# A change to a kernel

A Trainium2 kernel in raw Bass. Each change is traced through the code before it is run; then its result is given, and at the end why.

## The inputs

From the reference program:

~~~python
kernel_name = 'mk_prb_d1_jaxref_r4_5bc7a8'
_drawn_inputs = setup_inputs
def setup_inputs(seed: int=0):
    np.random.seed(seed)
    _w = jnp.asarray
    def _L0_attn_setup():
        import jax, jax.numpy as jnp
        import numpy as np
        D_MODEL = 256
        N_HEADS = 16
        D_HEAD = D_MODEL // N_HEADS
        WIN = 64
        NEG_INF = -1e+30
        def _band_mask(nb: int):
            ti = jnp.arange(WIN)[:, None]
            tj = jnp.arange(2 * WIN)[None, :]
            base = (tj >= ti + 1) & (tj <= ti + WIN)
            first = base & (tj >= WIN)
            rest = jnp.broadcast_to(base, (nb - 1, WIN, 2 * WIN))
            return jnp.concatenate([first[None], rest], axis=0)
        key = jax.random.key(seed)
        k1, k2, k3 = jax.random.split(key, 3)
        B, L = (4, 1024)
        x = jax.random.normal(k1, (B, L, D_MODEL), dtype=jnp.float32)
        w_qkv = jax.random.normal(k2, (D_MODEL, 3 * D_MODEL), dtype=jnp.float32) * (1.0 / np.sqrt(D_MODEL))
        w_out = jax.random.normal(k3, (D_MODEL, D_MODEL), dtype=jnp.float32) * (1.0 / np.sqrt(D_MODEL))
        return {'x': x, 'w_qkv': w_qkv, 'w_out': w_out}
    _L0_attn_in = _L0_attn_setup()
    def _L0_ffn_setup():
        import jax, jax.numpy as jnp
        import numpy as np
        E = 8
        K = 2
        CAP_FACTOR = 1.0
        key = jax.random.key(seed)
        k0, k1, k2, k3 = jax.random.split(key, 4)
        B, S, M, H = (4, 512, 256, 1024)
        x = jax.random.normal(k0, (B, S, M), jnp.float32)
        wg = jax.random.normal(k1, (M, E), jnp.float32) * 0.02
        w1 = jax.random.normal(k2, (E, M, H), jnp.float32) * 0.02
        b1 = jnp.zeros((E, H), jnp.float32)
        w2 = jax.random.normal(k3, (E, H, M), jnp.float32) * 0.02
        b2 = jnp.zeros((E, M), jnp.float32)
        return {'x': x, 'wg': wg, 'w1': w1, 'b1': b1, 'w2': w2, 'b2': b2}
    _L0_ffn_in = _L0_ffn_setup()
    _d = {'L0_attn_x': _L0_attn_in['x'], 'L0_attn_w_qkv': _L0_attn_in['w_qkv'], 'L0_attn_w_out': _L0_attn_in['w_out'], 'L0_ffn_wg': _L0_ffn_in['wg'], 'L0_ffn_w1': _L0_ffn_in['w1'], 'L0_ffn_b1': _L0_ffn_in['b1'], 'L0_ffn_w2': _L0_ffn_in['w2'], 'L0_ffn_b2': _L0_ffn_in['b2']}
    _x0 = _d['L0_attn_x']
    _d['L0_attn_x'] = jax.random.normal(jax.random.fold_in(jax.random.key(seed), 1), (4, 1024, 256), dtype=_x0.dtype)
    del _x0
    return _d
def setup_inputs(seed=0):
    import zlib
    import numpy as np
    out = dict(_drawn_inputs(seed))
    spreads = {'L0_ffn_b1': (0.0, 0.1), 'L0_ffn_b2': (0.0, 0.1)}
    factors = {}
    for name, (base, spread) in spreads.items():
        noise = np.random.default_rng([zlib.crc32(name.encode()), seed]).standard_normal(out[name].shape)
        drawn = base * np.exp(spread * noise) if base else spread * noise
        out[name] = jnp.asarray(drawn.astype(out[name].dtype))
    for name, factor in factors.items():
        out[name] = (out[name] * factor).astype(out[name].dtype)
    return out
~~~

## The kernel

This version passes the check below. Parts that the changes do not touch are left out, as marked.

~~~python
import concourse.bass as bass
from concourse import mybir
from contextlib import ExitStack
fp32 = mybir.dt.float32
fp32r = mybir.dt.float32r
bf16 = mybir.dt.bfloat16
u32 = mybir.dt.uint32
i32 = mybir.dt.int32
ALU = mybir.AluOpType
ACT = mybir.ActivationFunctionType
AX = mybir.AxisListType
P = 128
B, L, D = 4, 1024, 256
N = B * L
KD = D // P
NT = N // P
E, K, H = 8, 2, 1024
CAP = K * N // E
HC = H // P
ST = CAP // P
HALF = CAP // 2
NH, DH, WIN = 16, 16, 64
# ... lines 23 to 28 left out
def alone(eng, sem, value):
    eng.wait_ge(sem, value)
    eng.sem_inc(Mem.passed, 1)
def split_products(pe, out, pairs, n_start=True, n_stop=True):
    last, n = None, 3 * len(pairs)
# ... lines 34 to 39 left out
def norm_phase(nc, m, x, xn_dram, wg, w_qkv, w_out, b1, b2):
    G, C = 4, 4
    TURNS = NT // (G * C)
    ctx = ExitStack()
    with ctx:
        sb = lambda n, s, d: ctx.enter_context(nc.sbuf_tensor(n, s, d))
        sem = lambda n: ctx.enter_context(nc.semaphore(n))
        ps = lambda n: ctx.enter_context(nc.psum_tensor(n, [P, 512], fp32))
        each = lambda n: [sem(f"{n}{c}") for c in range(C)]
        xin = [sb(f"n_xin{c}", [P, G, D], fp32) for c in range(C)]
        xnb = [sb(f"n_xn{c}", [P, G, D], fp32) for c in range(C)]
        stats = sb("n_stats", [P, C, G, 6], fp32)
        total, gap, spread, gap2, mean, var, std, rstd = (
            sb(f"n_{n}", [P, C, G], fp32) for n in ("total", "gap", "spread", "gap2", "mean", "var", "std", "rstd"))
        eps = sb("n_eps", [P, 1], fp32)
# ... lines 55 to 62 stand in the diff
        x_in, norm_done, xn_out = each("n_x_in"), each("n_norm_done"), each("n_xn_out")
        wg_in, w_in = sem("n_wg_in"), sem("n_w_in")
        consts, made, chain = sem("n_consts"), sem("n_made"), sem("n_chain")
# ... lines 66 to 72 stand in the diff
        TD = KD * C
        def xn_free(eng, i, c):
            eng.wait_ge(xn_out[c], 16 * (i + 1))
            eng.wait_ge(t_done, i * TD + KD * (c + 1))
        def normalise(eng, c, tiles):
            for j in tiles:
                eng.tensor_scalar(xnb[c][:, j, :], xin[c][:, j, :], mean[:, c, j:j + 1], rstd[:, c, j:j + 1],
                                  ALU.subtract, ALU.mult).then_inc(norm_done[c], 1)
        @block.sync
        def _(sp):
            for c in range(C):
                sp.dma_start(xin[c][:, :, :], xv[:, c * G:(c + 1) * G, :]).then_inc(x_in[c], 16)
            for i in range(TURNS):
                for c in range(C):
                    sp.wait_ge(norm_done[c], G * (i + 1))
                    t = (i * C + c) * G
                    if i + 1 < TURNS:
                        sp.dma_start(xin[c][:, :, :], xv[:, t + C * G:t + (C + 1) * G, :]).then_inc(x_in[c], 16)
                    sp.dma_start(xnv[:, t:t + G, :], xnb[c][:, :, :]).then_inc(xn_out[c], 16)
            for c in range(C):
                sp.wait_ge(xn_out[c], 16 * (TURNS + 1))
        @block.gpsimd
        def _(pool):
            pool.memset(m.eye[:, :], 0.0).then_inc(made, 1)
            pool.wait_ge(made, 1)
            pool.affine_select(out=m.eye[:, :], in_=m.eye[:, :], compare_op=ALU.not_equal, fill=1.0,
                               base=0, pattern=[[-1, P]], channel_multiplier=1).then_inc(consts, 1)
            for c in range(C):
                pool.sem_inc(xn_out[c], 16)
            with pool.Fori(0, TURNS) as i:
                for c in range(C):
                    xn_free(pool, i, c)
                    alone(pool, rstd_done, i * C + c + 1)
                    normalise(pool, c, (G - 1,))
            pool.memset(m.mask[:, :, :], 0.0).then_inc(made, 1)
            n = 2
            for sign in (1, -1):
                pool.wait_ge(made, n)
                for first in range(2):
                    for s in range(2):
                        part = m.mask[s * WIN:(s + 1) * WIN, first, :]
                        pool.affine_select(out=part, in_=part, compare_op=ALU.is_ge, fill=NEG,
                                           base=-1 if sign == 1 else WIN, pattern=[[sign, 2 * WIN]],
                                           channel_multiplier=-sign).then_inc(made, 1)
                        n += 1
            pool.wait_ge(made, n)
            pool.memset(m.mask[:, 1, 0:WIN], NEG)
        @block.vector
        def _(dve):
            LINKS = 3 * C
# ... lines 123 to 125 left out
            def statistics(i, c):
# ... lines 127 to 133 left out
                dve.tensor_tensor(gap[:, c, :], even(1), even(4), ALU.subtract)
                link(dve.tensor_tensor(spread[:, c, :], even(2), even(5), ALU.add), n + 2)
                dve.tensor_scalar(mean[:, c, :], total[:, c, :], 0.5, None, ALU.mult)
                link(dve.scalar_tensor_tensor(gap2[:, c, :], gap[:, c, :], 0.25, gap[:, c, :], ALU.mult, ALU.mult),
                     n + 3)
                dve.scalar_tensor_tensor(var[:, c, :], spread[:, c, :], 1.0 / D, gap2[:, c, :], ALU.mult, ALU.add)\
                    .then_inc(var_done, 1)
            def finish(i, c):
                dve.wait_ge(std_done, i * C + c + 1)
                dve.reciprocal(rstd[:, c, :], std[:, c, :]).then_inc(rstd_done, 1)
                xn_free(dve, i, c)
                dve.wait_ge(rstd_done, i * C + c + 1)
                normalise(dve, c, range(G - 1))
            dve.memset(eps[:, :], EPS).then_inc(consts, 1)
            dve.memset(psL[:, :], 0.0).then_inc(consts, 1)
            with dve.Fori(0, TURNS) as i:
                for c in range(C):
                    statistics(i, c)
# ... lines 152 to 168 stand in the diff
            act.sem_inc(lT_copied, 1)
            act.sem_inc(l_copied, 1)
            act.wait_ge(consts, 3)
            def roots(i, c):
                act.wait_ge(var_done, i * C + c + 1)
                act.activation(std[:, c, :], var[:, c, :], ACT.Sqrt, bias=eps[:, 0:1]).then_inc(std_done, 1)
            with act.Fori(0, TURNS) as i:
                roots(i, 0)
                for c in range(C):
                    if c + 1 < C:
                        roots(i, c + 1)
                    if c == 0:
                        act.wait_ge(lT_done, i + 1)
                    for k in range(KD):
                        act.wait_ge(t_done, (i + 1) * TD + c * KD + k + 1)
                        act.activation(xT[:, c, k, :], psT[c % 2 * 2 + k][:, :], ACT.Copy).then_inc(xT_done, 1)
                act.wait_ge(lT_done, i + 2)
                act.activation(lT[:, :], psL[:, :], ACT.Copy).then_inc(lT_copied, 1)
                act.wait_ge(l_done, i + 1)
# ... lines 188 to 196 stand in the diff
            pe.sem_inc(lT_done, 1)
            pe.wait_ge(consts, 3)
            pe.wait_ge(wg_in, 16)
            with pe.Fori(0, TURNS) as i:
                for c in range(C):
                    pe.wait_ge(norm_done[c], G * (i + 1))
                    pe.wait_ge(xT_done, i * TD + KD * (c + 1))
                    for k in range(KD):
                        for j in range(G):
                            last = pe.transpose(psT[c % 2 * 2 + k][:, j * P:(j + 1) * P],
                                                xnb[c][:, j, k * P:(k + 1) * P], m.eye[:, :])
                        last.then_inc(t_done, 1)
                pe.wait_ge(xT_done, 4 + (i + 1) * TD)
                pe.wait_ge(lT_copied, i + 1)
                for k in range(KD):
                    for c in range(C):
                        last = pe.matmul(psL[32 * c:32 * c + E, :], wgs[:, k, :], xT[:, c, k, :],
                                         start=(k == 0), stop=(k == KD - 1))
                last.then_inc(lT_done, 1)
                pe.wait_ge(lT_copied, i + 2)
                pe.wait_ge(l_copied, i + 1)
                for j in range(G):
                    last = pe.transpose(psX[:, j * P:(j + 1) * P], lT[:, j * P:(j + 1) * P], m.eye[:, :])
# ... lines 220 to 226 stand in the diff
        sb = lambda n, s, d: ctx.enter_context(nc.sbuf_tensor(n, s, d))
        sem = lambda n: ctx.enter_context(nc.semaphore(n))
        ps = lambda n: ctx.enter_context(nc.psum_tensor(n, [P, 512], fp32))
        t8 = lambda n: sb(n, [P, NT, E], fp32)
        tc = lambda n, d=fp32: sb(n, [P, C], d)
        shifted, ex, score, tmp, tmp2, oh = t8("r_sh"), t8("r_ex"), t8("r_sc"), t8("r_t"), t8("r_t2"), t8("r_oh")
        red = sb("r_red", [P, NT], fp32)
        topv = sb("r_topv", [P, K, NT], fp32)
        den = sb("r_den", [P, NT], fp32)
        OH = sb("r_OH", [P, E, C], fp32)
        OHb = sb("r_OHb", [P, E, C], bf16)
        cum = sb("r_cum", [P, E, C], fp32)
        pos8 = sb("r_pos8", [P, E, C], fp32)
# ... lines 240 to 257 stand in the diff
        chain = sem("r_chain")
        sh_done = sem("r_sh_done")
        ex_done = sem("r_ex_done")
# ... lines 261 to 269 stand in the diff
            pool.memset(ones[:, :], 1.0).then_inc(consts, 1)
            pool.memset(ones_c[:, :], 1.0).then_inc(consts, 1)
            pool.wait_ge(consts, 3)
            pool.affine_select(out=tri[:, :], in_=ones[:, :], compare_op=ALU.is_gt, fill=0.0, base=0,
                               pattern=[[1, P]], channel_multiplier=-1).then_inc(consts, 1)
            it = dict(allow_small_or_imprecise_dtypes=True)
            pool.iota(iota_e[:, :], pattern=[[1, E]], base=0, channel_multiplier=0, **it).then_inc(consts, 1)
            pool.iota(iota_e8[:, :], pattern=[[1, E]], base=-E, channel_multiplier=0, **it).then_inc(consts, 1)
# ... lines 278 to 287 stand in the diff
            pe.wait_ge(oh_done, 1)
# ... lines 289 to 301 stand in the diff
            count = [0]
            def link(ins):
                count[0] += 1
                ins.then_inc(chain, 1)
                dve.wait_ge(chain, count[0])
            tokb = lambda t: t.unsqueeze(2).broadcast_to([P, NT, E])
            expb = lambda t: t.unsqueeze(1).broadcast_to([P, NT, E])
            link(dve.tensor_reduce(red[:, :], m.logits[:, :, :], AX.X, ALU.max))
            dve.tensor_tensor(shifted[:, :, :], m.logits[:, :, :], tokb(red[:, :]), ALU.subtract).then_inc(sh_done, 1)
# ... lines 311 to 313 left out
            link(dve.tensor_tensor(score[:, :, :], ex[:, :, :], tokb(red[:, :]), ALU.mult))
            dve.wait_ge(consts, 9)
            for k in range(K):
                link(dve.tensor_reduce(topv[:, k, :], score[:, :, :], AX.X, ALU.max))
                link(dve.tensor_tensor(tmp[:, :, :], score[:, :, :], tokb(topv[:, k, :]), ALU.is_equal))
                link(dve.tensor_tensor(tmp2[:, :, :], tmp[:, :, :], expb(iota_e8[:, :]), ALU.mult))
                link(dve.tensor_reduce(red[:, :], tmp2[:, :, :], AX.X, ALU.min))
                link(dve.tensor_tensor(oh[:, :, :], expb(iota_e8[:, :]), tokb(red[:, :]), ALU.is_equal))
                link(dve.tensor_copy(OH[:, :, k * NT:(k + 1) * NT].rearrange("p e t -> p t e"), oh[:, :, :]))
                if k == 0:
                    link(dve.scalar_tensor_tensor(score[:, :, :], oh[:, :, :], -4.0, score[:, :, :],
                                                  ALU.mult, ALU.add))
# ... lines 326 to 328 left out
            link(dve.tensor_tensor(topv[:, :, :], topv[:, :, :], den[:, :].unsqueeze(1).broadcast_to([P, K, NT]),
                                   ALU.mult))
            dve.wait_ge(sums_done, 1)
            tot = tot_ps[:, :].rearrange("p (e c) -> p e c", e=E)
            for e in range(E):
                link(dve.tensor_tensor_scan(cum[:, e, :], ones_c[:, :], tot[:, e, :], 0.0, ALU.mult, ALU.add))
            link(dve.tensor_tensor(pos8[:, :, :], cum[:, :, :], tot, ALU.subtract))
            link(dve.tensor_tensor(cum[:, :, :], pos8[:, :, :],
                                   pre_ps[:, :].rearrange("p (e c) -> p e c", e=E), ALU.add))
            link(dve.tensor_tensor(pos8[:, :, :], cum[:, :, :], OH[:, :, :], ALU.mult))
            link(dve.tensor_reduce(pos[:, :], pos8[:, :, :].rearrange("p e c -> p c e"), AX.X, ALU.add))
            link(dve.tensor_tensor(cum[:, :, :], OH[:, :, :],
                                   iota_e[:, :].unsqueeze(2).broadcast_to([P, E, C]), ALU.mult))
            link(dve.tensor_reduce(eid[:, :], cum[:, :, :].rearrange("p e c -> p c e"), AX.X, ALU.add))
            link(dve.tensor_scalar(valid[:, :], pos[:, :], float(CAP), None, ALU.is_lt))
            link(dve.tensor_tensor(m.gates[:, :], topv[:, :, :].rearrange("p k t -> p (k t)"), valid[:, :], ALU.mult))
            link(dve.tensor_tensor(kept[:, :], pos[:, :], valid[:, :], ALU.mult))
            link(dve.scalar_tensor_tensor(slotf[:, :], eid[:, :], float(CAP), kept[:, :], ALU.mult, ALU.add))
            link(dve.tensor_copy(m.slots[:, :], slotf[:, :]))
            link(dve.tensor_scalar(valid[:, :], valid[:, :], -2.0 * E * CAP, 2.0 * E * CAP, ALU.mult, ALU.add))
            link(dve.tensor_tensor(dslot[:, :], slotf[:, :], valid[:, :], ALU.add))
            link(dve.tensor_copy(dint[:, :], dslot[:, :]))
            link(dve.tensor_single_scalar(aint[:, :], dint[:, :], 7, ALU.arith_shift_right))
            link(dve.tensor_single_scalar(bint[:, :], dint[:, :], P - 1, ALU.bitwise_and))
# ... lines 353 to 371 stand in the diff
                                          ALU.mult, ALU.add))
def moe_phase(nc, m, xn_dram, w1, w2, y_dram):
    YR, FR = 4, 4
    ctx = ExitStack()
    with ctx:
# ... lines 377 to 385 stand in the diff
        xh, xl = sb("m_xh", [P, KD, CAP], fp32r), sb("m_xl", [P, KD, CAP], fp32r)
        hf = sb("m_hf", [P, FR, HALF], fp32)
        hh, hl = sb("m_hh", [P, 2, HC, HALF], fp32r), sb("m_hl", [P, 2, HC, HALF], fp32r)
        yb = sb("m_y", [P, YR, D], fp32)
# ... lines 390 to 392 left out
        raw1_in, raw2_in = sem("m_raw1_in"), sem("m_raw2_in")
        w1h_done, w1l_done, w2h_done, w2l_done = (sem(f"m_{n}") for n in ("w1h_d", "w1l_d", "w2h_d", "w2l_d"))
        idx_done = sem("m_idx_done")
        xg_in = [sem(f"m_xg_in{j}") for j in range(ST)]
# ... lines 397 to 403 left out
        U = 2 * HC
        TG = 2 * KD
        w1v = w1.rearrange("e (k p) h -> p (e k) h", p=P)
        w2v = w2.rearrange("e (c p) d -> p (e c) d", p=P)
        yv = y_dram.rearrange("(s p) d -> p s d", p=P)
        block = ctx.enter_context(nc.Block())
        def experts(eng, body):
            with eng.Fori(0, E - 1) as e:
                body(e, False)
# ... lines 413 to 420 stand in the diff
                    alone(sp, w1l_done, e + 1)
                    sp.dma_start(raw1[:, :, :], w1v[:, bass.ds((e + 1) * KD, KD), :]).then_inc(raw1_in, 16)
                    alone(sp, w2h_done, e + 1)
                    alone(sp, w2l_done, e + 1)
                    sp.dma_start(raw2[:, :, :], w2v[:, bass.ds((e + 1) * HC, HC), :]).then_inc(raw2_in, 16)
                for s in range(ST):
                    alone(sp, yb_done, e * ST + s + 3)
                    sp.dma_start(yv[:, bass.ds(e * ST + s, 1), :], yb[:, s % YR:s % YR + 1, :]).then_inc(y_out[s % YR], 16)
            experts(sp, body)
            for r in range(YR):
                sp.wait_ge(y_out[r], 16 * E * ST // YR)
        @block.gpsimd
        def _(pool):
            def gathers(e, first):
                if not first:
                    alone(pool, t_done, e * TG)
                pool.tensor_copy(idx[:, :], m.token_of[:, bass.ds(e * ST, ST)]).then_inc(idx_done, 1)
                alone(pool, idx_done, e + 1)
                for j in range(ST):
                    pool.indirect_dma_start(xg[j][:, :], None, xn_dram,
                                            bass.IndirectOffsetOnAxis(ap=idx[:, j:j + 1], axis=0))\
                        .then_inc(xg_in[j], 16)
            gathers(0, True)
            with pool.Fori(1, E) as e:
                gathers(e, False)
        @block.scalar
        def _(act):
            def w1_high(e):
                act.wait_ge(raw1_in, (e + 1) * 16)
                act.activation(w1h[:, :, :], raw1[:, :, :], ACT.Copy).then_inc(w1h_done, 1)
            def x_high(e):
                for g in range(TG):
# ... lines 453 to 459 stand in the diff
                    if u == 4:
                        act.wait_ge(y_done, e * ST)
                        act.wait_ge(raw2_in, (e + 1) * 16)
                        act.activation(w2h[:, :, :], raw2[:, :, :], ACT.Copy).then_inc(w2h_done, 1)
                    act.wait_ge(f_done, e * U + u + 1)
                    alone(act, hl_done, e * U + u + 1)
                    bias = m.b1T[:, bass.ds(e * HC + u % HC, 1)]
                    act.activation(hf[:, u % FR, :], psF[u % 4][:, :], ACT.Relu, bias=bias)
                    if u == 0:
                        alone(act, y_done, e * ST)
                    act.activation(hh[:, u // HC, u % HC, :], psF[u % 4][:, :], ACT.Relu, bias=bias)\
                        .then_inc(hh_done, 1)
                if not last:
                    w1_high(e + 1)
                    x_high(e + 1)
            experts(act, body)
        @block.vector
        def _(dve):
            def w1_low(e):
                dve.wait_ge(w1h_done, e + 1)
                dve.tensor_tensor(w1l[:, :, :], raw1[:, :, :], w1h[:, :, :].bitcast(fp32), ALU.subtract)\
                    .then_inc(w1l_done, 1)
            def x_low(e):
                for g in range(TG):
                    k, half = g % KD, g // KD
                    dve.wait_ge(xh_done, e * TG + g + 1)
                    dve.tensor_tensor(xl[:, k, half * HALF:(half + 1) * HALF], psT[g % 2][:, :],
                                      xh[:, k, half * HALF:(half + 1) * HALF].bitcast(fp32), ALU.subtract)\
                        .then_inc(xl_done, 1)
            def y_row(e, s):
                dve.wait_ge(y_done, e * ST + s + 1)
                if s >= YR:
                    dve.wait_ge(y_out[s % YR], 16 * (2 * e + 1))
                else:
                    dve.wait_ge(y_out[s % YR], 32 * e)
                dve.tensor_tensor(yb[:, s % YR:s % YR + 1, :], psY[s % 2][:, 0:D].unsqueeze(1),
# ... lines 496 to 502 stand in the diff
                    if u == 4:
                        dve.wait_ge(w2h_done, e + 1)
                        dve.tensor_tensor(w2l[:, :, :], raw2[:, :, :], w2h[:, :, :].bitcast(fp32), ALU.subtract)\
                            .then_inc(w2l_done, 1)
                    dve.wait_ge(hh_done, e * U + u + 1)
                    dve.tensor_tensor(hl[:, u // HC, u % HC, :], hf[:, u % FR, :],
                                      hh[:, u // HC, u % HC, :].bitcast(fp32), ALU.subtract).then_inc(hl_done, 1)
                if not last:
                    w1_low(e + 1)
                for s in range(ST):
                    if s == ST // 2 and not last:
# ... lines 514 to 516 left out
        @block.tensor
        def _(pe):
            def transposes(e):
                for g in range(TG):
                    k, half = g % KD, g // KD
                    pe.wait_ge(xl_done, e * TG + g + 1)
                    for j in range(ST // 2):
                        if k == 0:
                            pe.wait_ge(xg_in[half * ST // 2 + j], (e + 1) * 16)
                        last = pe.transpose(psT[g % 2][:, j * P:(j + 1) * P],
                                            xg[half * ST // 2 + j][:, k * P:(k + 1) * P], m.eye[:, :])
                    last.then_inc(t_done, 1)
            pe.sem_inc(xl_done, 2)
            transposes(0)
            def body(e, last):
                pe.wait_ge(w1h_done, e + 1)
                pe.wait_ge(w1l_done, e + 1)
                for u in range(U):
                    half, c = u // HC, u % HC
                    if c == 0:
                        pe.wait_ge(xl_done, e * TG + 2 + KD * (half + 1))
                    pe.wait_ge(hl_done, e * U + u + 1)
                    cols = slice(half * HALF, (half + 1) * HALF)
                    split_products(pe, psF[u % 4][:, :],
                                   [(w1h[:, k, c * P:(c + 1) * P], w1l[:, k, c * P:(c + 1) * P],
                                     xh[:, k, cols], xl[:, k, cols]) for k in range(KD)]).then_inc(f_done, 1)
                pe.wait_ge(w2h_done, e + 1)
                pe.wait_ge(w2l_done, e + 1)
                for s in range(ST):
                    half, j = s // (ST // 2), s % (ST // 2)
                    if s == ST // 2 and not last:
                        transposes(e + 1)
                    if j == 0:
                        pe.wait_ge(hl_done, e * U + FR + HC * (half + 1))
                    pe.wait_ge(yb_done, e * ST + s + 1)
                    split_products(pe, psY[s % 2][:, 0:D],
                                   [(hh[:, half, c, j * P:(j + 1) * P], hl[:, half, c, j * P:(j + 1) * P],
                                     w2h[:, c, :], w2l[:, c, :]) for c in range(HC)]).then_inc(y_done, 1)
            experts(pe, body)
def attention_phase(nc, m, x, xn_dram, y_dram, out):
# ... lines 557 to 559 left out
    BLK = 4
# ... lines 561 to 568 left out
    O_FIRST = 2 + 2 * KD
    PRO = NI - UT
    PARTS = {"x": UT, "q": 3 * KD, "k": 3 * KD, "o": 3 * KD, "v": 3 * KD}
    COST = {"x": 0.5, "q": 1, "k": 1, "o": 0.5, "v": 0.5}
    SHARE = [4, 0, 4, 4, 4, 4, 4, 4] + [3] * 8
    parts_at, done_at = [[] for _ in range(STEPS)], [[] for _ in range(STEPS)]
    at, spent = 0, 0
    for i, (kind, _) in enumerate(ITEMS):
        for part in range(PARTS[kind]):
# ... lines 578 to 585 left out
    with ctx:
        sb = lambda n, s, d: ctx.enter_context(nc.sbuf_tensor(n, s, d))
        sem = lambda n: ctx.enter_context(nc.semaphore(n))
# ... lines 589 to 621 left out
        o_even, o_free, o_high, o_low = (sem(f"a_o_{n}") for n in ("even", "free", "high", "low"))
# ... lines 623 to 629 left out
        block = ctx.enter_context(nc.Block())
# ... lines 631 to 657 left out
        def o_cols(parts, g):
            i = g // GRP % (STEPS // GRP)
            cols = slice((i % 2) * BLK * WIN, (i % 2 + 1) * BLK * WIN)
            return parts[g // STEPS % 2][:, i // 2, cols].rearrange("p (n t) -> p n t", n=BLK)
        @block.sync
        def _(sp):
# ... lines 664 to 706 left out
        def _(pool):
            slots = m.slots[:, :].rearrange("p (k t) -> p k t", k=K)
            pool.memset(kT[1][:, :, UL:WIN + UL], 0.0)
            pool.memset(va[1][:, UT - 1, :], 0.0).then_inc(zeroed, 1)
            pool.tensor_copy(idx[0][:, :, :], slots[:, :, 0:UT]).then_inc(idx_done, 1)
            def body(b, first, last):
                for t in range(BS):
                    u, s, r = t // STEPS, t % STEPS, t % PR
                    alone(pool, rsum_done, b * BS + t + 1)
                    for j in range(BLK):
                        e = pr[:, r, j, :]
                        pool.tensor_scalar(e, e, rsum[:, r, j:j + 1], 0.0, ALU.mult, ALU.add).then_inc(norm_done, 1)
                    if s == 0:
                        alone(pool, idx_done, b * 2 + u + 1)
                    if s % 2 == 0:
                        i = s // 2
                        if not (first and u == 0 and i < YG):
                            alone(pool, acc, (b * 2 + u) * K * UT + i - YG + 1)
                        pool.indirect_dma_start(yg[i % YG][:, :], None, y_dram,
                                                bass.IndirectOffsetOnAxis(ap=idx[u][:, i % K, i // K:i // K + 1],
                                                                          axis=0)).then_inc(yg_in[i % YG], 16)
                    if s == STEPS // 2 and not (last and u == 1):
                        pool.tensor_copy(idx[1 - u][:, :, :],
                                         slots[:, :, bass.ds(b * 2 * UT + (u + 1) * UT, UT)]).then_inc(idx_done, 1)
            batches(pool, body, lambda b: None)
        @block.scalar
        def _(act):
            def read_item(kind, j, u, n, bank):
# ... lines 735 to 737 left out
                if kind == "x":
                    act.activation(xTh[:, j, :], psA[bank][:, :], ACT.Copy).then_inc(x_high, 1)
# ... lines 740 to 744 left out
                else:
                    act.activation(va[u][:, j, :], psA[bank][:, 0:D], ACT.Copy).then_inc(item_free[bank], 1)
# ... lines 747 to 750 left out
            def steps(b, ts, first, last):
                for t in ts:
# ... lines 753 to 774 left out
                    if g is not None and g % GRP == GRP - 1:
                        act.wait_ge(o_free, b * (BS // GRP) + g // GRP + 1)
                        act.activation(o_cols(oTh, g), of[:, g // GRP % 2, :, :], ACT.Copy).then_inc(o_high, 1)
# ... lines 778 to 780 left out
        def _(dve):
# ... lines 782 to 798 left out
            def steps(b, ts, first, last):
                for t in ts:
# ... lines 801 to 829 left out
                    if g is not None and g < BS and g % 2 == 0:
# ... lines 831 to 835 left out
                        dve.wait_ge(yg_in[i % YG], 16 * (ub * (K * UT // YG) + i // YG + 1))
                        if k == 1:
                            dve.wait_ge(acc, ub * K * UT + i)
                        dve.scalar_tensor_tensor(res[u][:, tile, :], yg[i % YG][:, :],
                                                 m.gates[:, bass.ds(ub * UT + k * NT + tile, 1)],
                                                 res[u][:, tile, :], ALU.mult, ALU.add).then_inc(acc, 1)
                    g = lagged(t, LAG_O, first)
                    if g is not None and g < BS and g % GRP == GRP - 1:
                        r = g // GRP % 2
                        dve.wait_ge(o_even, b * (BS // GRP) + g // GRP + 1)
                        dve.scalar_tensor_tensor(of[:, r, :, :], group_out(r)[:, :, 1, :], parity[:, 1:2],
                                                 of[:, r, :, :], ALU.mult, ALU.add).then_inc(o_free, 1)
                    g = lagged(t, LAG_O + 1, first)
                    if g is not None and g % GRP == GRP - 1:
                        dve.wait_ge(o_high, b * (BS // GRP) + g // GRP + 1)
                        dve.tensor_tensor(o_cols(oTl, g), of[:, g // GRP % 2, :, :], o_cols(oTh, g).bitcast(fp32),
                                          ALU.subtract).then_inc(o_low, 1)
# ... lines 853 to 863 left out
        def _(pe):
# ... lines 865 to 900 left out
            def scores(b, t, first):
                u, s = t // STEPS % 2, t % STEPS
                mt, half, rows = s // (2 * GRP), s // GRP % 2, slice(32 * (s % GRP), 32 * (s % GRP) + 32)
# ... lines 904 to 915 left out
            def steps(b, ts, first, last):
                for t in ts:
# ... lines 918 to 920 left out
                    if g is not None and g < BS:
# ... lines 922 to 928 left out
                    if g is not None and g < BS and g % GRP == GRP - 1:
# ... lines 930 to 937 left out
                        for j in range(BLK):
                            blk = half * BLK + j
                            v = (va if blk % 2 else vs)[g // STEPS % 2]
                            for c in range(GRP):
                                heads = slice(mt * P + 32 * c, mt * P + 32 * (c + 1))
# ... lines 943 to 946 left out
                    if t < BS:
                        for i in range(NI):
                            parts = [part for item, part in parts_at[t % STEPS] if item == i]
# ... lines 950 to 954 left out
            def tail(b):
                steps(b, range(BS, BS + LAG_V + 1), False, True)
                for j in range(UT):
                    product("o", j, 1, count(b, 1, NI - UT + j, False, True), j % 2, False, 0, B * (BS // GRP), range(3 * KD))
            batches(pe, lambda b, first, last: steps(b, range(BS), first, last), tail)
def build(nc, x, w_qkv, w_out, wg, w1, b1, w2, b2, out):
    ctx = ExitStack()
    with ctx:
        sb = lambda n, s, d: ctx.enter_context(nc.sbuf_tensor(n, s, d))
        xn_dram = nc.dram_tensor("xn_scratch", (N, D), fp32, kind="Internal").ap()
        y_dram = nc.dram_tensor("y_scratch", (E * CAP, D), fp32, kind="Internal").ap()
        m = Mem()
        Mem.passed = ctx.enter_context(nc.semaphore("waits_passed"))
        m.eye = sb("eye", [P, P], fp32)
        m.mask = sb("mask", [P, 2, 2 * WIN], fp32)
        m.logits = sb("logits", [P, NT, E], fp32)
        m.wqkv_h, m.wqkv_l = sb("wqkv_h", [P, KD, 3 * D], fp32r), sb("wqkv_l", [P, KD, 3 * D], fp32r)
        m.wout_h, m.wout_l = sb("wout_h", [P, KD, D], fp32r), sb("wout_l", [P, KD, D], fp32r)
        m.gates = sb("gates", [P, K * NT], fp32)
        m.slots = sb("slots", [P, K * NT], u32)
        m.token_of = sb("token_of", [P, E * ST], u32)
# ... lines 976 to 983 stand in the diff
        'L0_ffn_b2']
def kernel(**inputs):
    import numpy as _np
    import concourse.bacc as _bacc
# ... lines 988 to 995 left out
    o = nc.dram_tensor("out_0", (B, L, D), fp32, kind="ExternalOutput").ap()
# ... lines 997 to 999 left out
~~~

## The check

Each version is built for the chip and then run in the instruction-level simulator with its race detector on. The run must end, and the outputs must be finite and agree with the reference within bounds. A version can fail by a data race, a semaphore race, a deadlock, NaN or inf, wrong values, a read of memory that it has not written, or a refusal by the build. The simulator fills memory that was never written with NaN and refuses most reads of bytes that still belong to an earlier tile.

## Change 1, to the kernel above

~~~diff
--- before.py
+++ after.py
@@ -55,8 +55,6 @@
         xT = sb("n_xT", [P, C, KD, G * P], fp32)
         lT = sb("n_lT", [P, G * P], fp32)
         wgs = sb("n_wg", [P, KD, E], fp32)
-        raw_qkv = sb("n_rawqkv", [P, KD, 3 * D], fp32)
-        raw_out = sb("n_rawout", [P, KD, D], fp32)
         raw_b1 = sb("n_rawb1", [E * HC, P], fp32)
         psT = [ps(f"n_psT{i}") for i in range(4)]
         psL, psX, psB = ps("n_psL"), ps("n_psX"), ps("n_psB")
@@ -66,7 +64,7 @@
         var_done, std_done, rstd_done = sem("n_var_done"), sem("n_std_done"), sem("n_rstd_done")
         t_done, xT_done = sem("n_t_done"), sem("n_xT_done")
         lT_done, lT_copied, l_done, l_copied = sem("n_lT_done"), sem("n_lT_copied"), sem("n_l_done"), sem("n_l_copied")
-        hi_done, b1_t = sem("n_hi_done"), sem("n_b1_t")
+        b1_t = sem("n_b1_t")
         xv = x.rearrange("b (t p) d -> p (b t) d", p=P)
         xnv = xn_dram.rearrange("(t p) d -> p t d", p=P)
         block = ctx.enter_context(nc.Block())
@@ -152,17 +150,14 @@
                     if c:
                         finish(i, c - 1)
                 finish(i, C - 1)
-            dve.wait_ge(hi_done, 2)
-            dve.tensor_tensor(m.wqkv_l[:, :, :], raw_qkv[:, :, :], m.wqkv_h[:, :, :].bitcast(fp32), ALU.subtract)
-            dve.tensor_tensor(m.wout_l[:, :, :], raw_out[:, :, :], m.wout_h[:, :, :].bitcast(fp32), ALU.subtract)
             dve.wait_ge(b1_t, 1)
             dve.tensor_copy(m.b1T[:, :], psB[:, 0:E * HC])
         @block.scalar
         def _(act):
             act.dma_start(wgs[:, :, :], wg.rearrange("(k p) e -> p k e", p=P)).then_inc(wg_in, 16)
             act.dma_start(raw_b1[:, :], b1.rearrange("e (c p) -> (e c) p", p=P)).then_inc(w_in, 16)
-            act.dma_start(raw_qkv[:, :, :], w_qkv.rearrange("(k p) n -> p k n", p=P)).then_inc(w_in, 16)
-            act.dma_start(raw_out[:, :, :], w_out.rearrange("(k p) n -> p k n", p=P)).then_inc(w_in, 16)
+            act.dma_start(m.raw_qkv[:, :, :], w_qkv.rearrange("(k p) n -> p k n", p=P)).then_inc(w_in, 16)
+            act.dma_start(m.raw_out[:, :, :], w_out.rearrange("(k p) n -> p k n", p=P)).then_inc(w_in, 16)
             for e in range(E):
                 act.dma_start(m.b2b[:, e, :], b2[e:e + 1, :].broadcast_to([P, D])).then_inc(w_in, 16)
             act.sem_inc(xT_done, 4)
@@ -188,9 +183,6 @@
                 act.activation(m.logits[:, bass.ds(i * C * G, C * G), :].rearrange("p (c j) e -> p j c e", c=C),
                                psX[:, :].rearrange("p (j c r) -> p j c r", j=G, c=C)[:, :, :, 0:E],
                                ACT.Copy).then_inc(l_copied, 1)
-            act.wait_ge(w_in, 16 * (3 + E))
-            act.activation(m.wqkv_h[:, :, :], raw_qkv[:, :, :], ACT.Copy).then_inc(hi_done, 1)
-            act.activation(m.wout_h[:, :, :], raw_out[:, :, :], ACT.Copy).then_inc(hi_done, 1)
         @block.tensor
         def _(pe):
             pe.sem_inc(t_done, TD)
@@ -220,7 +212,7 @@
                 last.then_inc(l_done, 1)
             pe.wait_ge(w_in, 16 * (3 + E))
             pe.transpose(psB[:, 0:E * HC], raw_b1[:, :], m.eye[0:E * HC, 0:E * HC]).then_inc(b1_t, 1)
-def route_phase(nc, m):
+def route_phase(nc, m, w1, w2):
     C = K * NT
     ctx = ExitStack()
     with ctx:
@@ -240,18 +232,19 @@
         ones_c = tc("r_ones")
         eid, pos, valid, kept, slotf, dslot = tc("r_eid"), tc("r_pos"), tc("r_valid"), tc("r_kept"), tc("r_slotf"), tc("r_ds")
         dint, aint, bint = tc("r_di", i32), tc("r_ai", i32), tc("r_bi", i32)
-        af, bf = tc("r_af"), tc("r_bf")
+        af, bf = tc("r_af", bf16), tc("r_bf", bf16)
         tri = sb("r_tri", [P, P], bf16)
         ones = sb("r_onesb", [P, P], bf16)
         zeros = sb("r_zeros", [P, P], bf16)
         iota_e = sb("r_iota_e", [P, E], fp32)
         iota_e8 = sb("r_iota_e8", [P, E], fp32)
         iota_p = sb("r_iota_p", [P, 1], fp32)
-        iota_t = sb("r_iota_t", [P, K, NT], fp32)
+        iota_t = sb("r_iota_t", [P, K, NT], bf16)
         iota_b = sb("r_iota_b", [P, P], bf16)
-        R = 4
-        ohB = sb("r_ohB", [P, R, P], bf16)
-        ohA = sb("r_ohA", [P, R, 2, E * ST], bf16)
+        R = 16
+        ohB = sb("r_ohB", [P, 2, R, P], bf16)
+        ohA = sb("r_ohA", [P, 2, R, E * ST], bf16)
+        ohV = sb("r_ohV", [P, 2, R, 2, E * ST], bf16)
         tabp = sb("r_tabp", [P, E * ST], fp32)
         pre_ps, tot_ps, tab_ps = ps("r_pre"), ps("r_tot"), ps("r_tab")
         consts = sem("r_consts")
@@ -261,9 +254,17 @@
         oh_done = sem("r_oh_done")
         sums_done = sem("r_sums")
         hot_ready = sem("r_hot")
+        hot_a = sem("r_hot_a")
+        w_in, high, split = sem("r_w_in"), sem("r_high"), sem("r_split")
         hot_used = sem("r_hot_used")
         tab_done = sem("r_tab_done")
         block = ctx.enter_context(nc.Block())
+        to_split = [(m.raw_qkv, m.wqkv_h, m.wqkv_l), (m.raw_out, m.wout_h, m.wout_l), (m.raw1, m.w1h, m.w1l)]
+        @block.sync
+        def _(sp):
+            sp.dma_start(m.raw1[:, :, :], w1[0].rearrange("(k p) h -> p k h", p=P)).then_inc(w_in, 16)
+            sp.dma_start(m.raw2[:, :, :], w2[0].rearrange("(c p) d -> p c d", p=P)).then_inc(w_in, 16)
+            sp.wait_ge(w_in, 32)
         @block.gpsimd
         def _(pool):
             pool.memset(zeros[:, :], 0.0).then_inc(consts, 1)
@@ -278,10 +279,24 @@
             pool.iota(iota_p[:, :], pattern=[[1, 1]], base=0, channel_multiplier=1, **it).then_inc(consts, 1)
             pool.iota(iota_t[:, :, :], pattern=[[0, K], [1, NT]], base=0, channel_multiplier=0, **it).then_inc(consts, 1)
             pool.iota(iota_b[:, :], pattern=[[1, P]], base=0, channel_multiplier=0, **it).then_inc(consts, 1)
+            for i, (raw, high_part, low_part) in enumerate(to_split):
+                pool.wait_ge(high, i + 1)
+                pool.tensor_tensor(low_part[:, :, :], raw[:, :, :], high_part[:, :, :].bitcast(fp32), ALU.subtract)\
+                    .then_inc(split, 1)
         @block.scalar
         def _(act):
             act.wait_ge(sh_done, 1)
             act.activation(ex[:, :, :], shifted[:, :, :], ACT.Exp).then_inc(ex_done, 1)
+            for i, (raw, high_part, _) in enumerate(to_split):
+                if raw is m.raw1:
+                    act.wait_ge(w_in, 32)
+                act.activation(high_part[:, :, :], raw[:, :, :], ACT.Copy).then_inc(high, 1)
+            for g in range(C // R):
+                act.wait_ge(hot_a, g + 1)
+                if g >= 2:
+                    act.wait_ge(hot_used, g - 1)
+                act.activation(ohV[:, g % 2, :, 1, :], ohA[:, g % 2, :, :], ACT.Copy, scale=iota_p[:, 0:1])\
+                    .then_inc(hot_ready, 1)
         @block.tensor
         def _(pe):
             pe.wait_ge(consts, 9)
@@ -289,13 +304,13 @@
             flat = OHb[:, :, :].rearrange("p e c -> p (e c)")
             pe.matmul(pre_ps[:, :], tri[:, :], flat, start=True, stop=True)
             pe.matmul(tot_ps[:, :], ones[:, :], flat, start=True, stop=True).then_inc(sums_done, 1)
-            hot = lambda r: ohA[:, r, :, :].rearrange("p a c -> p (a c)")
             pe.matmul(tab_ps[:, 0:2 * E * ST], zeros[:, :], zeros[:, :], start=True, stop=False)
-            with pe.Fori(0, C // R) as i:
+            for g in range(C // R):
+                pe.wait_ge(hot_ready, 3 * (g + 1))
                 for r in range(R):
-                    pe.wait_ge(hot_ready, 3 * (i * R + r + 1))
-                    pe.matmul(tab_ps[:, 0:2 * E * ST], ohB[:, r, :], hot(r), start=False, stop=False)\
-                        .then_inc(hot_used, 1)
+                    last = pe.matmul(tab_ps[:, 0:2 * E * ST], ohB[:, g % 2, r, :],
+                                     ohV[:, g % 2, r, :, :].rearrange("p a c -> p (a c)"), start=False, stop=False)
+                last.then_inc(hot_used, 1)
             pe.matmul(tab_ps[:, 0:2 * E * ST], zeros[:, :], zeros[:, :], start=False, stop=True).then_inc(tab_done, 1)
         @block.vector
         def _(dve):
@@ -353,19 +368,19 @@
             link(dve.tensor_copy(af[:, :], aint[:, :]))
             link(dve.tensor_copy(bf[:, :], bint[:, :]))
             tcol = iota_t[:, :, :].rearrange("p k t -> p (k t)")
-            def one_hots(c, r):
-                col = lambda t: t[:, bass.ds(c, 1)]
-                dve.tensor_scalar(ohB[:, r, :], iota_b[:, :], col(bf), None, ALU.is_equal).then_inc(hot_ready, 1)
-                dve.tensor_scalar(ohA[:, r, 0, :], iota_b[:, 0:E * ST], col(af), col(tcol),
-                                  ALU.is_equal, ALU.mult).then_inc(hot_ready, 1)
-                dve.tensor_scalar(ohA[:, r, 1, :], iota_b[:, 0:E * ST], col(af), iota_p[:, 0:1],
-                                  ALU.is_equal, ALU.mult).then_inc(hot_ready, 1)
-            for r in range(R):
-                one_hots(r, r)
-            with dve.Fori(1, C // R) as i:
-                for r in range(R):
-                    dve.wait_ge(hot_used, i * R + r - R + 1)
-                    one_hots(i * R + r, r)
+            for g in range(C // R):
+                cols = slice(g * R, (g + 1) * R)
+                wide = lambda t, n: t[:, cols].unsqueeze(2).broadcast_to([P, R, n])
+                if g >= 2:
+                    dve.wait_ge(hot_used, g - 1)
+                    dve.wait_ge(hot_ready, 3 * (g - 1))
+                dve.tensor_tensor(ohA[:, g % 2, :, :], iota_b[:, 0:E * ST].unsqueeze(1).broadcast_to([P, R, E * ST]),
+                                  wide(af, E * ST), ALU.is_equal).then_inc(hot_a, 1)
+                dve.tensor_tensor(ohB[:, g % 2, :, :], iota_b[:, :].unsqueeze(1).broadcast_to([P, R, P]),
+                                  wide(bf, P), ALU.is_equal).then_inc(hot_ready, 1)
+                dve.wait_ge(hot_a, g + 1)
+                dve.tensor_tensor(ohV[:, g % 2, :, 0, :], ohA[:, g % 2, :, :], wide(tcol, E * ST), ALU.mult)\
+                    .then_inc(hot_ready, 1)
             dve.wait_ge(tab_done, 1)
             link(dve.tensor_copy(tabp[:, :], tab_ps[:, E * ST:2 * E * ST]))
             link(dve.scalar_tensor_tensor(m.token_of[:, :], tab_ps[:, 0:E * ST], float(P), tabp[:, :],
@@ -377,9 +392,7 @@
         sb = lambda n, s, d: ctx.enter_context(nc.sbuf_tensor(n, s, d))
         sem = lambda n: ctx.enter_context(nc.semaphore(n))
         ps = lambda n: ctx.enter_context(nc.psum_tensor(n, [P, 512], fp32))
-        raw1 = sb("m_raw1", [P, KD, H], fp32)
-        raw2 = sb("m_raw2", [P, HC, D], fp32)
-        w1h, w1l = sb("m_w1h", [P, KD, H], fp32r), sb("m_w1l", [P, KD, H], fp32r)
+        raw1, raw2, w1h, w1l = m.raw1, m.raw2, m.w1h, m.w1l
         w2h, w2l = sb("m_w2h", [P, HC, D], fp32r), sb("m_w2l", [P, HC, D], fp32r)
         idx = sb("m_idx", [P, ST], u32)
         xg = [sb(f"m_xg{j}", [P, D], fp32) for j in range(ST)]
@@ -413,8 +426,8 @@
             body(E - 1, True)
         @block.sync
         def _(sp):
-            sp.dma_start(raw1[:, :, :], w1v[:, 0:KD, :]).then_inc(raw1_in, 16)
-            sp.dma_start(raw2[:, :, :], w2v[:, 0:HC, :]).then_inc(raw2_in, 16)
+            sp.sem_inc(raw1_in, 16)
+            sp.sem_inc(raw2_in, 16)
             def body(e, last):
                 if not last:
                     alone(sp, w1h_done, e + 1)
@@ -453,7 +466,7 @@
                     act.wait_ge(t_done, e * TG + g + 1)
                     act.activation(xh[:, g % KD, (g // KD) * HALF:(g // KD + 1) * HALF], psT[g % 2][:, :], ACT.Copy)\
                         .then_inc(xh_done, 1)
-            w1_high(0)
+            act.sem_inc(w1h_done, 1)
             x_high(0)
             def body(e, last):
                 for u in range(U):
@@ -496,7 +509,7 @@
                                   m.b2b[:, bass.ds(e, 1), :], ALU.add).then_inc(yb_done, 1)
             dve.sem_inc(hl_done, FR)
             dve.sem_inc(yb_done, 2)
-            w1_low(0)
+            dve.sem_inc(w1l_done, 1)
             x_low(0)
             def body(e, last):
                 for u in range(U):
@@ -976,8 +989,15 @@
         with ExitStack() as inner:
             m.b1T = inner.enter_context(nc.sbuf_tensor("b1T", [P, E * HC], fp32))
             m.b2b = inner.enter_context(nc.sbuf_tensor("b2b", [P, E, D], fp32))
-            norm_phase(nc, m, x, xn_dram, wg, w_qkv, w_out, b1, b2)
-            route_phase(nc, m)
+            m.raw1 = inner.enter_context(nc.sbuf_tensor("raw1", [P, KD, H], fp32))
+            m.raw2 = inner.enter_context(nc.sbuf_tensor("raw2", [P, HC, D], fp32))
+            m.w1h = inner.enter_context(nc.sbuf_tensor("w1h", [P, KD, H], fp32r))
+            m.w1l = inner.enter_context(nc.sbuf_tensor("w1l", [P, KD, H], fp32r))
+            with ExitStack() as early:
+                m.raw_qkv = early.enter_context(nc.sbuf_tensor("raw_qkv", [P, KD, 3 * D], fp32))
+                m.raw_out = early.enter_context(nc.sbuf_tensor("raw_out", [P, KD, D], fp32))
+                norm_phase(nc, m, x, xn_dram, wg, w_qkv, w_out, b1, b2)
+                route_phase(nc, m, w1, w2)
             moe_phase(nc, m, xn_dram, w1, w2, y_dram)
         attention_phase(nc, m, x, xn_dram, y_dram, out)
 _INS = ['L0_attn_x', 'L0_attn_w_qkv', 'L0_attn_w_out', 'L0_ffn_wg', 'L0_ffn_w1', 'L0_ffn_b1', 'L0_ffn_w2',
~~~

### Trace

1. Hunks in order.
- norm buffers: `raw_qkv` and `raw_out` go from local to `m.raw_qkv` and `m.raw_out`. `hi_done` goes.
- norm DVE: the two low subtractions and their `hi_done` wait go.
- norm ACT: the DMAs target the `m.` buffers. The wait on `w_in` and the two high copies go.
- route: new arguments `w1, w2`. `af`, `bf`, `iota_t` become bf16. R goes 4 to 16. `ohB`, `ohA`, `ohV` get two slots. New semaphores are `hot_a`, `w_in`, `high`, `split`. SP loads expert 0 weights, ACT and Pool split three weight pairs, and ACT makes one half of `ohV`.
- route PE and DVE: the loops become four groups.
- moe: buffers come from `m`, first increments replace the first loads, and `w1_high(0)` and `w1_low(0)` go.
- build: new allocations, with `early` closed before `moe_phase`.

2. Does anyone still wait for the weight DMAs in norm? ACT's `wait_ge(w_in, 16 * (3 + E))` goes, but PE keeps the same wait, for 176. Transfers on `w_in`: b1, qkv, out and eight b2 rows = 11, and 11 × 16 = 176. PE meets it before the `psB` transpose, and the norm block ends after that. Route's reads of `m.raw_qkv` follow landed data.

3. Splits in route. ACT writes `high_part`, `high` goes to 1, 2, 3, and Pool waits 1, 2, 3 before each subtraction. Only ACT raises `high`. For raw1, ACT waits `w_in` 32, which is both loads in full (16 + 16), so the sum cannot be met by one of them. Pool reads raw1 after `high` 3, hence after the landing. Pool operands are all SBUF, which the Trainium skill (GPSIMD page) allows. `split` has no waiter; the readers are in later blocks. `w1l` is written under the name `m.w1l`, which moe reads.

4. moe start. SP adds 16 to `raw1_in` and `raw2_in`. ACT's e=0 wait on `raw2_in` is 16: met, with raw2 landed in route, where SP waited 32. The first raw1 DMA waits `w1h_done` 1 and `w1l_done` 1, given by ACT and DVE `sem_inc`. `w1_high(1)` waits `raw1_in` 32 = 16 + 16, so it needs the full DMA. PE's e=0 waits of 1 are met by the `sem_inc` lines, and the bytes came from route. `w1_high(1)` raises `w1h_done` to 2, for e=1. The counts agree.

5. Does bf16 lose index bits? `dslot` is at most below 8192 + 16384 = 24576, and shifted by 7 that is below 192. `bf` is at most 127, `iota_t` at most 31, `iota_p` at most 127. All are integers below 256, exact in bf16. Dropped tokens give `af` ≥ 128, which matches none of the 64 columns. The values survive.

6. Shapes. CAP = 2 × 4096 / 8 = 1024, ST = 8, E × ST = 64, C = 64, so C // R = 4 groups. `wide(af, 64)` is [P,16,64], the same as `ohA[:, g % 2]`. `ohV[:, slot, r]` flattened is 128 columns, and `tab_ps[:, 0:128]` matches. The columns 0:64 hold t and 64:128 hold p, as `token_of` expects. Route's one-hot buffers take 8 + 4 + 8 KiB, and the m buffers 32 KiB were in moe already. Far below 208 KiB for norm and route; moe is unchanged.

7. Who raises `hot_ready`? DVE: `ohB` +1 and `ohV[..., 0, :]` +1 per group. ACT: `ohV[..., 1, :]` +1 per group. PE waits `3 * (g + 1)`. In the version before, all three came from DVE in one order. Question: can PE's wait for 3 at g=0 be met without ACT's increment?

8. DVE by hand. g=0: A0 (`hot_a` 1), B0 (`hot_ready` +1), wait `hot_a` 1, V0 (+1). g=1: the `if g >= 2` waits do not apply; A1 (`hot_a` 2), B1 (+1), wait `hot_a` 2, V1 (+1). No line in g=1 waits for ACT: `hot_a` is DVE's own. So DVE alone can bring `hot_ready` to 3 with B1, and to 4 with V1. ACT's increment for group 0 is ordered only after `hot_a` 1, not before B1. The wait for 3 can be met by {B0, V0, ACT0} or by {B0, V0, B1}. In the second case PE reads `ohV[:, 0, :, 1, :]` while ACT writes it.

9. Does some other line order ACT0 before B1? `hot_used` is raised by PE only after its wait, so it cannot order it. ACT may still be copying raw1 behind `w_in` 32, with no link to DVE there. Nothing closes it. By durations ACT's 1024 elements run beside B0's 2048, so ACT0 will probably land before B1 and the values would come out right. That is timing, not an order.

10. Middle group, g=2. DVE waits `hot_used` 1 and `hot_ready` 3. The latter is already met by its own four increments, so it proves nothing about ACT. The overwrite of `ohA[:, 0]` against ACT's read for group 0 leans on `hot_used` 1, which itself rests on the ambiguous 3. PE's wait for 6 at g=1 has the same defect: DVE could bring 4, plus B2 and V2 once `hot_used` 1 has passed. Last group: PE waits 12, the full total of 8 + 4, which cannot be reached without ACT's fourth. That one is sound.

11. Deadlock? PE g=0 needs three increments, which come; ACT g=2 waits `hot_used` 1, DVE g=3 waits `hot_used` 2, PE reaches each. No cycle.

12. Other ACT accesses. `scale=iota_p[:, 0:1]` is written by Pool; DVE waits `consts` 9 before A0, and ACT waits `hot_a`, so the order carries over.

13. Weighing. Weights, bf16 values, shapes, space and moe counts close. The open place is `hot_ready`, raised by two engines with DVE free to run one group ahead. The ambiguous wait exists on every schedule; the actual early read of `ohV` happens only on an unlucky one. The forecast is a semaphore race on `hot_ready` in the route phase, with an `ohV` data race as the nearest alternative.

Verdict before the run: it fails with a semaphore race (chance of passing: 8 in 100).

### Result

The version failed with a semaphore race.

~~~text
SemaphoreRace: PE (I-573) waits for semaphore $134 r_hot >= 3, which can be met by DVE (I-741) (incremented it to 1), DVE (I-743) (incremented it to 2), DVE (I-745) (incremented it to 3) and also by DVE (I-741) (incremented it to 1), DVE (I-743) (incremented it to 2), Activation (I-556) (incremented it to 4): on hardware the wait may pass after either.
~~~

## Trying a fix

Steps 7 and 8 found it: `r_hot` is `hot_ready`, and PE's wait for 3 at group 0 can count DVE's I-745, which is B1, in place of Activation's I-556. Step 10's DVE wait shares the slip. ACT's increments need their own semaphore at all three places.

~~~diff
--- before.py
+++ after.py
@@ -255,5 +255,5 @@
         sums_done = sem("r_sums")
         hot_ready = sem("r_hot")
-        hot_a = sem("r_hot_a")
+        hot_a, hot_v = sem("r_hot_a"), sem("r_hot_v")
         w_in, high, split = sem("r_w_in"), sem("r_high"), sem("r_split")
         hot_used = sem("r_hot_used")
@@ -297,5 +297,5 @@
                     act.wait_ge(hot_used, g - 1)
                 act.activation(ohV[:, g % 2, :, 1, :], ohA[:, g % 2, :, :], ACT.Copy, scale=iota_p[:, 0:1])\
-                    .then_inc(hot_ready, 1)
+                    .then_inc(hot_v, 1)
         @block.tensor
         def _(pe):
@@ -307,5 +307,6 @@
             pe.matmul(tab_ps[:, 0:2 * E * ST], zeros[:, :], zeros[:, :], start=True, stop=False)
             for g in range(C // R):
-                pe.wait_ge(hot_ready, 3 * (g + 1))
+                pe.wait_ge(hot_ready, 2 * (g + 1))
+                pe.wait_ge(hot_v, g + 1)
                 for r in range(R):
                     last = pe.matmul(tab_ps[:, 0:2 * E * ST], ohB[:, g % 2, r, :],
@@ -374,5 +375,5 @@
                 if g >= 2:
                     dve.wait_ge(hot_used, g - 1)
-                    dve.wait_ge(hot_ready, 3 * (g - 1))
+                    dve.wait_ge(hot_v, g - 1)
                 dve.tensor_tensor(ohA[:, g % 2, :, :], iota_b[:, 0:E * ST].unsqueeze(1).broadcast_to([P, R, E * ST]),
                                   wide(af, E * ST), ALU.is_equal).then_inc(hot_a, 1)
~~~

Each semaphore now has one raiser: DVE brings `hot_ready` to 2 per group, ACT brings `hot_v` to 1, and PE needs both. `hot_used` 1 then proves that ACT has read `ohA` slot 0 and PE has read both halves of `ohV`. DVE's wait for `g - 1` is met by ACT's group `g - 2`, so no cycle arises. One semaphore more is a small cost. A second fault hidden in the weight handover is the remaining risk. Chance of passing: 88 in 100.

The patched version passed the check.

The run confirms that separate counts for DVE and ACT end the refusal, and that no second fault showed in the simulator; the patched version was not run on a chip. The patch is a cure and gives up no part of the change: DVE may still start group 1 without waiting for ACT. The new DVE wait on `hot_v` adds no order, since `hot_used` already follows PE's wait for the same count. The weight handover was not tested alone.

## Why change 1 failed

The rule that decides here, where every increment adds 1: an increment that a wait for at least a count did not count is safe only when it is ordered after the wait, or after the increments that were counted. ACT's first increment and DVE's third are ordered neither way against each other. Before the change DVE raised every step of `hot_ready` itself, in its own order, so the three it had made named the work that was done.

A chip could be harmed: the code lets PE read the half of `ohV` that ACT is still writing, and the Trainium skill's overview calls unsynced concurrent access to the same memory a real hazard.

The trace in hindsight. The forecast was right; step 8 decided it, with the set {B0, V0, B1}.

Step 10 holds for DVE's wait in group 2 and for PE's wait for 6. It passes over PE's wait for 9 in group 2, which has the same defect: once `hot_used` 2 has passed, DVE's eight increments need only one more, and that need not be ACT's for group 2.

Step 9's forecast by durations is false for this run: it says ACT0 "will probably land before B1", but in the message DVE's B1 comes first. The step names ACT's possible delay behind its earlier copy and then sets it aside by element count. Step 13 leans on the same guess when it leaves the early read to an "unlucky" schedule.

The failed run by itself does not settle steps 2 to 6; the patched version keeps the lines they cover and passes in the simulator.

To carry over. When one of several equal increments of a shared counting semaphore moves to another engine, check whether either engine can make a later increment of that size that is ordered neither after the wait nor after all the increments that the wait is meant to count; if it can, the total no longer names which work is done.
